# A change to a kernel

A Trainium2 kernel in raw Bass. Each change is traced through the code before it is run; then its result is given, and at the end why.

## The inputs

From the reference program:

~~~python
kernel_name = 'mk_rec_standalone_d1_rec_r8_67ad18'
~~~

The reference program's inputs, by name, type and shape:

~~~text
r_coords: float32 [2048, 10, 2]
r_region_idx: int32 [2048, 10]
r_poi_idx: int32 [2048, 10]
r_car_idx: int32 [2048]
r_week_idx: int32 [2048]
r_time_idx: int32 [2048]
L0_rec_region_tbl: float32 [1250, 8]
L0_rec_poi_tbl: float32 [64, 4]
L0_rec_car_tbl: float32 [62500, 16]
L0_rec_week_tbl: float32 [7, 3]
L0_rec_time_tbl: float32 [1440, 8]
L0_rec_W_rp: float32 [12, 32]
L0_rec_b_rp: float32 [32]
L0_rec_W_co: float32 [2, 8]
L0_rec_b_co: float32 [8]
L0_rec_conv_w: float32 [3, 40, 32]
L0_rec_conv_b: float32 [32]
L0_rec_Wih0: float32 [1024, 59]
L0_rec_Whh0: float32 [1024, 256]
L0_rec_bih0: float32 [1024]
L0_rec_bhh0: float32 [1024]
L0_rec_Wih1: float32 [1024, 256]
L0_rec_Whh1: float32 [1024, 256]
L0_rec_bih1: float32 [1024]
L0_rec_bhh1: float32 [1024]
L0_rec_W1: float32 [256, 512]
L0_rec_b1: float32 [512]
L0_rec_W2: float32 [512, 1024]
L0_rec_b2: float32 [1024]
L0_rec_W3: float32 [1024, 512]
L0_rec_b3: float32 [512]
~~~

## The kernel

This version passes the check below. Parts that the changes do not touch are left out, as marked.

~~~python
from contextlib import ExitStack
import concourse.bass as bass
from concourse import mybir
F32 = mybir.dt.float32
F32R = mybir.dt.float32r
F16 = mybir.dt.float16
BF16 = mybir.dt.bfloat16
I32 = mybir.dt.int32
ALU = mybir.AluOpType
ACT = mybir.ActivationFunctionType
AX = mybir.AxisListType
P = 128
NCOL = 512
GATE_I, GATE_F, GATE_G, GATE_O = range(4)
GATE_ORDER = (GATE_I, GATE_G, GATE_F, GATE_O)
HI, LO = 0, 1
DMA = 16
# ... lines 18 to 22 left out
PAIR = 2
PAIR_WIN = 4
# ... lines 25 to 30 stand in the diff
    def __init__(self, layer, t, counts, bank0, before, slots=None, first=False, last=False, batch=None,
                 x_part=None):
        self.layer, self.t, self.first, self.last = layer, t, first, last
# ... lines 34 to 36 left out
        self.opening = False
        self.follows_opening = False
        self.opens_f = layer == 0 and isinstance(t, int) and t == 1
        self.tile, self.half, self.rec, self.split = counts
        self.bank0 = bank0
        self.before = before
        self.read_slot, self.write_slot = slots if slots else ((t + 1) % 2, t % 2)
        self.gates = [g for g in GATE_ORDER if not (first and g == GATE_F)]
    def place(self, j, g):
        return j * len(self.gates) + self.gates.index(g)
    def bank(self, j, g):
# ... lines 48 to 62 left out
    return Cell(layer, t, base.counts(layer, t), bank0, before, first=(t == 0), last=(layer == 1 and t == last_t),
                batch=base.batch, x_part=x_part)
def opening_cells(steps):
    base = Base(0, steps, plain)
    first = make_cell(base, 0, 0, 0, None, steps - 1)
    first.opening = True
    second = make_cell(base, 0, 1, 6 % 4, (0, base.tile(1)), steps - 1)
    second.x_part = None
    second.follows_opening = True
    return (first, second) + early_cells(base, steps - 1)
def early_cells(base, last_t):
    bank = 14 % 4
# ... lines 75 to 81 left out
    def cell(base, layer, t, bank0, before):
        return "cell", make_cell(base, layer, t, bank0, before, last_t)
# ... lines 84 to 86 left out
        bank = (14 + 6) % 4
# ... lines 88 to 96 left out
            yield "cell", Cell(0, t, (tile + 8, half + 2, rec + 2, half + 2), bank, (1, tile), slots=(odd, even),
                               batch=n, x_part=2)
            yield "cell", Cell(1, None, (tile, half, rec, rec + 2), bank, (0, tile + 16), slots=(even, odd))
# ... lines 100 to 111 left out
        before = (0, base.tiles + tiles)
# ... lines 113 to 133 left out
def build(nc, d):
    B, T, _ = d["r_coords"].shape
    REG, D_REG = d["region_tbl"].shape
    POI, D_POI = d["poi_tbl"].shape
    CAR, D_CAR = d["car_tbl"].shape
    WEEK, D_WEEK = d["week_tbl"].shape
# ... lines 140 to 142 left out
    TAPS, D_NV, D_CONV = d["conv_w"].shape
    D_FEAT = D_REG + D_POI + 2
    D_EMB = D_CAR + D_WEEK + D_TIME
    D_X = D_CONV + D_EMB
    GATES, H = d["Whh0"].shape
    HK = H // P
    M = GATES // P
    D1, D2, D3 = d["W1"].shape[1], d["W2"].shape[1], d["W3"].shape[1]
    K1, K2, O = D1 // P, D2 // P, D3 // P
    STEPS = T - TAPS + 1
    NB = B // NCOL
    GR = NCOL // P
    TT = P // D_CONV
    CH = STEPS // TT
    WIN = (TT + TAPS - 1)
    KF = WIN * D_FEAT
    KP = PAIR_WIN * D_FEAT
    Q = 32
    HALF = NCOL // 2
# ... lines 162 to 167 left out
    with ExitStack() as ctx:
        def sb(name, shape, dt, stack=ctx):
            return stack.enter_context(nc.sbuf_tensor(name, shape, dt))
        def sem(name):
            return ctx.enter_context(nc.semaphore(name))
# ... lines 173 to 182 left out
        feat_t = sb("feat_t", [KF, CH, NCOL], F32)
# ... lines 184 to 189 left out
        emb_in = sb("emb_in", [P, NCOL], F32R)
        wx_rep = sb("wx_rep", [P, M, 7, Q], F32)
        wx = sb("wx", [3 * Q, GATES], F32R)
        we = sb("we", [P, GATES], F32R)
        wh = sb("wh", [P, 3, 2, HK, GATES], F16)
        w_head = sb("w_head", [P, 2, HK, D3], F32R)
# ... lines 196 to 201 left out
        ident = sb("ident", [P, P], F32)
# ... lines 203 to 211 left out
        with ExitStack() as early:
            PAD = (WIN - TAPS) * D_FEAT
            proj_nat = sb("proj_nat", [BIAS_AT + 1, TAPS * D_NV + 1], F32, early)
            proj_t = sb("proj_t", [TAPS * D_NV, PAD + TAPS * D_FEAT + PAD], F32, early)
            proj_bias = sb("proj_bias", [TAPS * D_NV + 1, 1], F32, early)
            conv_w = sb("conv_w", [TAPS * D_NV + 1, TT, D_CONV], F32, early)
# ... lines 218 to 223 stand in the diff
            poi_rest = sb("poi_rest", [P, 2, D_POI], F32, early)
            poi_part = sb("poi_part", [P, 3, D_POI], BF16, early)
            poi_block = sb("poi_block", [P, SIDES, 3, D_POI], BF16, early)
            poi_number = sb("poi_number", [P, 1], F32, early)
# ... lines 228 to 236 left out
        x_in = sb("x_in", [3 * Q, STEPS, NCOL], F32R)
        emb_gates = sb("emb_gates", [P, M, NCOL], F32)
# ... lines 239 to 244 left out
        with ExitStack() as before_layer0:
            w2 = sb("w2", [P, K1, D2], F32, before_layer0)
            w1_nat = sb("w1_nat", [P, HK, D1], F32, before_layer0)
            w1_t = sb("w1_t", [P, K1, H + 1], F32, before_layer0)
# ... lines 249 to 253 left out
        with ExitStack() as before_layer1:
            w_nat.extend(sb(f"w_nat{i}", [P, M, H], F32, before_layer1) for i in (1, 2))
            w12_t = sb("w12_t", [P, K2, H + 1], F32, before_layer1)
        layer_buffers(1)
        with ExitStack() as before_head:
            w3 = sb("w3", [P, K2, D3], F32, before_head)
        h_last = sb("h_last", [P, 2, HK, NCOL], F32R)
        y = sb("y", [P, GR, D3], F32)
        acc = ctx.enter_context(nc.psum_tensor("acc", [P, 4, NCOL], F32))
        aux = ctx.enter_context(nc.psum_tensor("aux", [P, 4, NCOL], F32))
# ... lines 264 to 267 left out
        wx_in = sem("wx_in")
# ... lines 269 to 275 stand in the diff
        zeroed, proj_zeroed, proj_t_zeroed, block_zeroed = (sem("zeroed"), sem("proj_zeroed"), sem("proj_t_zeroed"),
# ... lines 277 to 292 left out
        wh_acc, wh_hi_put, wh_lo_put = sem("wh_acc"), sem("wh_hi_put"), sem("wh_lo_put")
        wx_copied = sem("wx_copied")
        wx_acc, wx_hi_put, wx_lo_put = sem("wx_acc"), sem("wx_hi_put"), sem("wx_lo_put")
        emb_copied = sem("emb_copied")
# ... lines 297 to 303 stand in the diff
        one_ready, head_sum_step, head_bias_acc, head_bias_put = (sem("one_ready"), sem("head_sum_step"),
                                                                  sem("head_bias_acc"), sem("head_bias_put"))
        coords_first_put = sem("coords_first_put")
        first_turned, first_turned_put = sem("first_turned"), sem("first_turned_put")
# ... lines 308 to 314 stand in the diff
        x_put = [sem("x0_put"), sem("x1_put"), sem("x2_put")]
# ... lines 316 to 318 left out
        gate_acc, gate_act = both("gate_acc"), both("gate_act")
        gate_sum = sem("gate_sum")
        ig_done, fc_done, c_done, tanh_c_done = both("ig_done"), both("fc_done"), both("c_done"), both("tanh_c_done")
        h_full_done, h_hi_done, h_done = both("h_full_done"), both("h_hi_done"), both("h_done")
# ... lines 323 to 340 stand in the diff
        def x_count(part, n):
            return ((n * 3 + HALVES_DMAS) * DMA, (n * 3 * (TT - 1) + PAIR * HALVES_DMAS) * DMA,
                    (n + 1) * (3 * TT * DMA))[part]
# ... lines 344 to 352 left out
        def put_x(eng, t, rows, chunk_cols, cols, put):
            for q, part in enumerate((conv_hi, conv_lo, conv_hi)):
                eng.dma_start(x_in[q * Q:(q + 1) * Q, t, cols].bitcast(F32),
                              part[rows, :, :].rearrange("p c n -> p (c n)")[:, chunk_cols].bitcast(F32)
                              ).then_inc(put, DMA)
# ... lines 358 to 365 left out
        def _(sp):
            def load(out, src, loaded):
                sp.dma_start(out, src, allow_slow_non_contiguous=True).then_inc(loaded, DMA)
            def rows_of(k, begin, end):
# ... lines 370 to 382 stand in the diff
                load(proj_nat[row:row + D_REG + D_POI, col:col + D_RP], d["W_rp"], proj_in)
                load(proj_nat[row + D_REG + D_POI:row + D_FEAT, col + D_RP:col + D_NV], d["W_co"], proj_in)
            bias_row = proj_nat[BIAS_AT:BIAS_AT + 1, 0:TAPS * D_NV].rearrange("a (k c) -> a k c", k=TAPS)
            load(bias_row[:, :, 0:D_RP], d["b_rp"].rearrange("(a k c) -> a k c", a=1, k=1)
# ... lines 387 to 433 left out
        def _(pool):
# ... lines 435 to 468 left out
            for n in range(NB):
# ... lines 470 to 523 left out
                else:
                    for c in range(CH):
                        pool.wait_ge(turned[c], n)
                    if n == 1:
                        pool.wait_ge(later_coords_in, DMA)
# ... lines 529 to 533 left out
                    rows = GR * (2 + 2 * WIN)
# ... lines 535 to 542 left out
        def _(act):
            def load(out, src, loaded):
                act.dma_start(out, src, allow_slow_non_contiguous=True).then_inc(loaded, DMA)
# ... lines 546 to 552 stand in the diff
            load(poi_flat[:, :], d["r_poi_idx"][0:NCOL, :].rearrange("b t -> (b t)").rearrange("(r n) -> r n", n=NCOL),
                 poi_flat_in)
            for side in range(SIDES):
                load(poi_tbl[side * POI:(side + 1) * POI, :], d["poi_tbl"], poi_tbl_in)
            def put_proj():
# ... lines 558 to 561 left out
                nc.scalar.copy(proj_bias[:, :], aux[0:TAPS * D_NV + 1, 1, BIAS_AT:BIAS_AT + 1]).then_inc(proj_put, 1)
# ... lines 563 to 568 left out
            def repeat_wx():
                act.wait_ge(wx_scaled, 1)
                for k, first_col, copies, width in ((0, 0, 3, D_CONV), (3, D_CONV, 4, D_EMB)):
                    nc.scalar.copy(wx_rep[:, :, k:k + copies, 0:width],
                                   wx_nat[:, :, first_col:first_col + width].unsqueeze(2)
                                   .to_broadcast([P, M, copies, width])).then_inc(wx_copied, 1)
            def put_w12(m):
                bank = acc[:, (m + 2) % 4, :]
                act.wait_ge(w12_acc, m + 1)
                nc.scalar.copy(w12_t[:, m, :], bank[:, 0:H + 1]).then_inc(w12_put, 1)
# ... lines 579 to 584 left out
            def put_wx_hi():
                for b in range(4):
                    act.wait_ge(wx_acc, b + 1)
                    out, rows = (wx, 3 * Q) if b < 2 else (we, 4 * Q)
                    nc.scalar.copy(out[0:rows, b % 2 * NCOL:(b % 2 + 1) * NCOL], aux[0:rows, WX_BANKS[b], :]
# ... lines 590 to 596 stand in the diff
            def elu_parts(chunk, cols):
                act.wait_ge(conv_acc, chunk + 1)
# ... lines 599 to 604 left out
                nc.scalar.activation(relu_part[:, cols], aux[:, 3, cols], ACT.Relu,
                                     bias=conv_bias[:, 0:1]).then_inc(relu_done, 1)
# ... lines 607 to 609 left out
            def emb_tanhs(n, source):
# ... lines 611 to 614 left out
                nc.scalar.activation(emb_in[:, :], source, ACT.Tanh).then_inc(emb_step, 1)
            def put_emb_gates(n, part):
                for i, (j, g, bank) in enumerate(EMB_PARTS[part]):
                    act.wait_ge(emb_gates_acc, n * M + EMB_BEFORE[part] + i + 1)
                    nc.scalar.copy(emb_gates[:, g * HK + j, :], aux[:, bank, :]).then_inc(emb_gates_put, 1)
            def cell_acts(s):
                layer = s.layer
                for j in range(HK):
                    if layer == 1:
# ... lines 624 to 630 stand in the diff
                            act.wait_ge(gate_acc[layer], count)
                            source = acc[:, s.bank(j, g), :]
                        m = g * HK + j
                        nc.scalar.activation(gates[layer][:, j, g, :], source,
                                             ACT.Tanh if g == GATE_G else ACT.Sigmoid,
                                             bias=gate_bias[:, layer, m:m + 1],
                                             scale=unscale[:, layer, m:m + 1]).then_inc(gate_act[layer], 1)
# ... lines 638 to 643 stand in the diff
                               acc[:, b, :].rearrange("p (k a) -> p k a", k=2)).then_inc(w1_put, 1)
# ... lines 645 to 654 left out
            act.wait_ge(coords_in, DMA)
# ... lines 656 to 659 left out
            put_turned(feat_t[0:KP, 0, :], acc[0:KP, 1, :], first_turned, 1, first_turned_put)
            put_wh_hi(0, 3, 4)
            elu_parts(0, slice(0, HALF))
# ... lines 663 to 678 stand in the diff
            second, *others = others
            cell_acts(second)
# ... lines 681 to 697 left out
        def _(dve):
# ... lines 699 to 703 left out
            nc.vector.memset(one_col[:, :], 1.0).then_inc(one_ready, 1)
# ... lines 705 to 710 stand in the diff
                raw, wrap = idx_raw[k][:, groups, :], idx_wrap[:, groups, :]
                nc.vector.tensor_scalar(wrap, raw, 0.0, float(rows), ALU.is_lt, ALU.mult).then_inc(idx_step, 1)
# ... lines 713 to 717 left out
            def small_indices():
                dve.wait_ge(small_idx_in, 3 * DMA)
# ... lines 720 to 731 left out
            def week_lookup():
                rows = [P, NB * GR, D_WEEK, WEEK]
                dve.wait_ge(small_put, 1)
                dve.wait_ge(week_number_ready, 1)
                nc.vector.tensor_tensor(week_hot[:, :, :], small_idx[:, DAY_AT:DAY_AT + NB * GR].unsqueeze(2)
                                        .to_broadcast([P, NB * GR, WEEK]),
                                        week_number[:, :].unsqueeze(1).to_broadcast([P, NB * GR, WEEK]),
                                        ALU.is_equal).then_inc(week_step, 1)
                dve.wait_ge(week_step, 1)
                dve.wait_ge(week_tbl_in, DMA)
                nc.vector.tensor_tensor(week_part[:, :, :, :], week_hot[:, :, :].unsqueeze(2).to_broadcast(rows),
                                        week_tbl[:, :, :].rearrange("p w d -> p d w").unsqueeze(1).to_broadcast(rows),
                                        ALU.mult).then_inc(week_step, 1)
                dve.wait_ge(week_step, 2)
                nc.vector.tensor_reduce(week_rows[:, :, :], week_part[:, :, :, :], AX.X, ALU.add
                                        ).then_inc(week_put, 1)
            def row_maxima(i):
                dve.wait_ge(w_in[i], DMA)
                nc.vector.tensor_reduce(row_max[:, i, :], w_nat[i][:, :, :], AX.X, ALU.max,
                                        apply_absolute_value=True).then_inc(row_max_done, 1)
# ... lines 752 to 782 left out
            def put_wx_lo():
                for b in range(4):
                    out, rows = (wx, 3 * Q) if b < 2 else (we, 4 * Q)
                    cols = slice(b % 2 * NCOL, (b % 2 + 1) * NCOL)
# ... lines 787 to 798 left out
            def add_biases():
# ... lines 800 to 802 left out
                nc.vector.tensor_copy(b2_col[:, :], aux[:, 3, 4 * M:BIASES]).then_inc(b2_put, 1)
# ... lines 804 to 806 left out
            def add_head_bias():
                dve.wait_ge(w12_put, K2)
                dve.wait_ge(b2_put, 1)
                nc.vector.tensor_tensor(b12[:, :], w12_t[:, :, H], b2_col[:, :], ALU.add).then_inc(b12_ready, 1)
            def sum_head_bias():
                dve.wait_ge(w3_in, DMA)
# ... lines 813 to 815 left out
                for k in range(1, K2):
                    dve.wait_ge(head_sum_step, k)
                    nc.vector.scalar_tensor_tensor(head_sum[:, :], w3[:, k, :], b12[:, k:k + 1], head_sum[:, :],
# ... lines 819 to 825 stand in the diff
                nc.vector.tensor_scalar(poi_wrap[:, :], poi_flat[:, :], 0.0, float(POI), ALU.is_lt, ALU.mult
                                        ).then_inc(poi_step, 1)
                dve.wait_ge(poi_step, 1)
                nc.vector.tensor_tensor(poi_wrap[:, :], poi_wrap[:, :], poi_flat[:, :], ALU.add).then_inc(poi_step, 1)
# ... lines 830 to 839 stand in the diff
            def poi_parts():
                dve.wait_ge(poi_tbl_in, SIDES * DMA)
                rest = poi_tbl
                for k in range(3):
                    nc.vector.tensor_copy(poi_part[:, k, :], rest[:, :] if k == 0 else poi_rest[:, k - 1, :]
                                          ).then_inc(poi_part_put, 1)
                    if k < 2:
                        dve.wait_ge(poi_part_put, k + 1)
                        nc.vector.tensor_tensor(poi_rest[:, k, :], rest[:, :] if k == 0 else poi_rest[:, k - 1, :],
                                                poi_part[:, k, :], ALU.subtract).then_inc(poi_part_step, 1)
                        dve.wait_ge(poi_part_step, k + 1)
                dve.wait_ge(block_zeroed, 1)
                dve.wait_ge(poi_part_put, 3)
                for side in range(SIDES):
                    rows = slice(side * POI, (side + 1) * POI)
                    nc.vector.tensor_copy(poi_block[rows, side, :, :], poi_part[rows, :, :]).then_inc(poi_block_put, 1)
            def put_poi():
                dve.wait_ge(poi_acc, 1)
                rows = aux[:, 2, 0:GR * T * 3 * D_POI].rearrange("p (r s q f) -> p r s q f", s=SIDES, q=3, f=D_POI)
                nc.vector.tensor_copy(poi_sum[:, :, :, :], rows[:, :, :, 2, :]).then_inc(poi_sum_step, 1)
# ... lines 860 to 905 left out
            def update_c(s, layer, j):
                tile = s.tile + j * len(s.gates)
                c = cell_c[layer][:, j, :]
                i_gate, f_gate, g_gate = (gates[layer][:, j, g, :] for g in (GATE_I, GATE_F, GATE_G))
                if layer == 0 and not s.first:
                    if s.opens_f:
                        dve.wait_ge(emb_gates_put, (s.batch + 1) * M)
                    for g in s.gates[0:-1]:
                        add_embeddings(s, j, g)
                dve.wait_ge(gate_act[layer], tile + 2)
                if s.first:
                    nc.vector.tensor_tensor(c, i_gate, g_gate, ALU.mult).then_inc(c_done[layer], 1)
                else:
                    nc.vector.tensor_tensor(ig[:, j, :], i_gate, g_gate, ALU.mult).then_inc(ig_done[layer], 1)
                if not s.first:
                    if layer == 0:
                        add_embeddings(s, j, GATE_O)
                    dve.wait_ge(gate_act[layer], tile + 3)
                    nc.vector.tensor_tensor(c, f_gate, c, ALU.mult).then_inc(fc_done[layer], 1)
                    dve.wait_ge(ig_done[layer], s.rec + (j + 1))
                    dve.wait_ge(fc_done[layer], s.rec + (j + 1))
                    nc.vector.tensor_tensor(c, c, ig[:, j, :], ALU.add).then_inc(c_done[layer], 1)
            def update_h(s, layer, j):
                split = s.split + j
                o_gate, th = gates[layer][:, j, GATE_O, :], tanh_c[layer][:, j, :]
                dve.wait_ge(gate_act[layer], s.tile + (j + 1) * len(s.gates))
                dve.wait_ge(tanh_c_done[layer], s.half + (j + 1))
                if s.last:
                    last = s.batch * HK + j
                    nc.vector.tensor_tensor(h_full[:, j, :], o_gate, th, ALU.mult).then_inc(last_step, 1)
                    dve.wait_ge(last_step, last * 2 + 1)
                    nc.vector.tensor_copy(h_last[:, HI, j, :], h_full[:, j, :]).then_inc(last_step, 1)
                    dve.wait_ge(last_step, last * 2 + 2)
                    nc.vector.tensor_tensor(h_last[:, LO, j, :], h_full[:, j, :], h_last[:, HI, j, :].bitcast(F32),
                                            ALU.subtract).then_inc(h_done[layer], 1)
                    return
                hi = h_part[layer][:, s.write_slot, HI, j, :]
                lo = h_part[layer][:, s.write_slot, LO, j, :]
                nc.vector.tensor_tensor(h_full[:, j, :], o_gate, th, ALU.mult).then_inc(h_full_done[layer], 1)
                nc.vector.tensor_tensor(hi, o_gate, th, ALU.mult).then_inc(h_hi_done[layer], 1)
# ... lines 946 to 951 stand in the diff
                    sums(s, 0)
                    if s.left is not None:
                        update_h(s.left, 1, 1)
                    update_c(s, layer, 0)
                    sums(s, 1)
                    update_c(s, layer, 1)
                    update_h(s, layer, 0)
                    update_h(s, layer, 1)
                elif layer == 0:
                    update_c(s, layer, 0)
                    update_c(s, layer, 1)
                    update_h(s, layer, 0)
                    update_h(s, layer, 1)
                else:
                    update_c(s, layer, 0)
                    update_h(s, layer, 0)
                    update_c(s, layer, 1)
                    if not s.leaves:
                        update_h(s, layer, 1)
# ... lines 971 to 985 stand in the diff
            row_scales(1)
# ... lines 987 to 1007 stand in the diff
            later = slice(GR, NB * GR)
            indices(1, "region", REG, later, (later_idx_in, 2 * DMA))
            cell(third)
# ... lines 1011 to 1016 left out
            dve.wait_ge(b3_in, DMA)
# ... lines 1018 to 1036 left out
                        nc.vector.tensor_tensor(y[:, g, :], aux[:, g, :], b_head[:, :], ALU.add
                                                ).then_inc(y_put, 1)
# ... lines 1039 to 1045 stand in the diff
                    mm = nc.tensor.matmul(acc[:, (m + 2) % 4, 0:H + 1], w2[:, k, m * P:(m + 1) * P], w1_t[:, k, :],
                                          start=(k == 0), stop=(k == K1 - 1))
                mm.then_inc(w12_acc, 1)
            def turn_wh(i, free, begin=0):
                for a, ready in enumerate(free, begin):
                    k, q = QUARTERS[a]
                    if a < 2:
                        pe.wait_ge(w_scaled[i], (a + 1) * (M // 2))
                    pe.wait_ge(*ready)
                    for b in range(4):
                        m = 4 * q + b
                        mm = nc.tensor.transpose(aux[:, WH_BANKS[i][a], b * P:(b + 1) * P],
                                                 w_nat[i][:, m, k * P:(k + 1) * P], ident[:, :])
                    mm.then_inc(wh_acc, 1)
            def turn_wx(free):
                pe.wait_ge(wx_copied, 3)
                for b in range(4):
                    first_copy, copies = (0, 3) if b < 2 else (3, 4)
                    pe.wait_ge(*free[b])
                    for i in range(4):
                        m = b % 2 * 4 + i
                        mm = nc.tensor.transpose(aux[0:copies * Q, WX_BANKS[b], i * P:(i + 1) * P],
# ... lines 1068 to 1074 left out
            def turn_proj():
                rows, cols = BIAS_AT + 1, TAPS * D_NV + 1
# ... lines 1077 to 1083 left out
            def band():
                pe.wait_ge(proj_put, 2)
                pe.wait_ge(conv_w_in, 2 * DMA)
                for s in range(TT):
                    at = PAD - s * D_FEAT
                    mm = nc.tensor.matmul(aux[0:KF, 0, s * D_CONV:(s + 1) * D_CONV], proj_t[:, at:at + KF],
# ... lines 1090 to 1093 left out
            def spread_poi(begin, end):
                pe.wait_ge(poi_spread_ready, 1)
                pe.wait_ge(poi_row_put, 1)
                for i in range(begin, end):
                    if i == 3:
                        pe.wait_ge(small_put, 1)
                    elif i == 4:
                        pe.wait_ge(poi_hot_put, 1)
                    nc.tensor.matmul(spread_bank(i), poi_spread[:, i, :], poi_row[:, :], start=True, stop=True
                                     ).then_inc(poi_spread_acc, 1)
            def poi_rows():
                pe.wait_ge(poi_block_put, SIDES)
                pe.wait_ge(poi_hot_put, POI_PIECES)
                width = SIDES * 3 * D_POI
                for g in range(GR // SIDES):
                    for t in range(T):
                        at = (g * T + t) * width
                        mm = nc.tensor.matmul(aux[:, 2, at:at + width], poi_hot[:, g * P:(g + 1) * P, t],
                                              poi_block[:, :, :, :].rearrange("k s q f -> k (s q f)"),
                                              start=True, stop=True)
# ... lines 1114 to 1122 stand in the diff
            def sum_head_bias():
                pe.wait_ge(one_ready, 1)
                pe.wait_ge(head_sum_step, K2)
                nc.tensor.matmul(aux[:, 0, :], one_col[:, 0:1].to_broadcast([P, P]), head_sum[:, :], start=True,
                                 stop=True).then_inc(head_bias_acc, 1)
            def turn_steps(out, begin, steps, done):
                for g in range(GR):
                    mm = nc.tensor.transpose(out[0:steps * D_FEAT, g * P:(g + 1) * P],
                                             feat[:, g, begin:begin + steps, :].rearrange("p t f -> p (t f)"),
                                             ident[:, :])
                mm.then_inc(done, 1)
            def turn_emb(out):
                for g in range(GR):
                    mm = nc.tensor.transpose(out[:, g * P:(g + 1) * P],
                                             emb[:, g, :, :].rearrange("p q f -> p (q f)"), ident[:, :])
                mm.then_inc(emb_turned, 1)
            def conv_pair(s):
                for half in range(2):
                    mm = nc.tensor.matmul(aux[half * 2 * D_CONV:(half + 1) * 2 * D_CONV, 3, 0:HALF],
                                          conv_band[0:KP, 0:2 * D_CONV], feat_t[0:KP, s, half * HALF:(half + 1) * HALF],
                                          start=True, stop=True)
                mm.then_inc(conv_acc, 1)
            def emb_product(n, part):
                for j, g, bank in EMB_PARTS[part]:
# ... lines 1147 to 1152 stand in the diff
                if s.follows_opening:
                    pe.wait_ge(x_second_put, HALVES_DMAS * DMA)
                if s.x_part is not None:
                    pe.wait_ge(x_put[s.x_part], x_count(s.x_part, s.batch))
                for j in range(HK):
                    for g in s.gates:
                        m = g * HK + j
                        rows = slice(m * P, (m + 1) * P)
# ... lines 1161 to 1176 stand in the diff
                                    pe.wait_ge(h_done[0], s.half + (c + 1))
                                for a, b in ((HI, HI), (HI, LO), (LO, HI)):
                                    mm = nc.tensor.matmul(bank, wh[:, 1, a, c, rows],
# ... lines 1180 to 1182 left out
                        if not s.first:
                            for c in range(HK):
                                if opens:
                                    pe.wait_ge(h_done[layer], s.half + (c - 1 + (ahead if layer == 1 else 0)))
                                for a, b in ((HI, HI), (HI, LO), (LO, HI)):
                                    mm = nc.tensor.matmul(bank, wh[:, own_w, a, c, rows],
                                                          h_part[layer][:, s.read_slot, b, c, :],
                                                          start=False, stop=(c == HK - 1 and a == LO))
                        mm.then_inc(gate_acc[layer], 1)
# ... lines 1192 to 1197 stand in the diff
                    mm = nc.tensor.transpose(acc[:, k // 2, (k % 2 * HK + a) * P:(k % 2 * HK + a + 1) * P],
# ... lines 1199 to 1213 stand in the diff
            turn_proj()
            poi_rows()
            for m in range(6, K2):
# ... lines 1217 to 1221 left out
            for even_odd in range(2):
                pe.wait_ge(rows_first_in[even_odd], 2 * GR * DMA)
            pe.wait_ge(poi_put, SIDES)
            pe.wait_ge(coords_first_put, 1)
            pe.wait_ge(w12_put, K2)
            turn_steps(acc[:, 1, :], 0, PAIR_WIN, first_turned)
            turn_wh(0, [(wh_lo_put, 1)], begin=3)
            pe.wait_ge(first_turned_put, 1)
# ... lines 1230 to 1262 stand in the diff
            pe.wait_ge(wh_lo_put, 12)
            cell(fifth)
            sum_head_bias()
            for stage in stages(pe, NB, STEPS):
# ... lines 1267 to 1277 left out
                elif kind == "emb_gates":
                    n, part = stage[1:]
                    if part == 0:
                        pe.wait_ge(emb_ready, (n + 1) * 2)
                        pe.wait_ge(turned_put[0], n + 1)
                    else:
                        pe.wait_ge(emb_gates_put, n * M + EMB_BEFORE[part])
# ... lines 1285 to 1321 left out
~~~

## The check

Each version is built for the chip and then run in the instruction-level simulator with its race detector on. The run must end, and the outputs must be finite and agree with the reference within bounds. A version can fail by a data race, a semaphore race, a deadlock, NaN or inf, wrong values, a read of memory that it has not written, or a refusal by the build. The simulator fills memory that was never written with NaN and refuses most reads of bytes that still belong to an earlier tile.

## Change 1, to the kernel above

~~~diff
--- before.py
+++ after.py
@@ -25,6 +25,7 @@
 SIDES = 2
 POI_PIECES = 5
 WARM_UP = 8
+W2_PARTS = 4
 CAR_AT, TIME_AT, DAY_AT, SMALL = 0, 32, 64, 96
 BIAS_AT = 64
 class Cell:
@@ -218,6 +219,7 @@
             small_raw = sb("small_raw", [SMALL, P], I32, early)
             small_wrap = sb("small_wrap", [SMALL, P], F32, early)
             small_rows = sb("small_rows", [SMALL, 2], F32, early)
+            b1_nat = sb("b1_nat", [K1, P], F32, early)
             bias_nat = sb("bias_nat", [BIASES, P], F32, early)
             poi_sum = sb("poi_sum", [P, GR // SIDES * T, SIDES, D_POI], F32, early)
             poi_tbl = sb("poi_tbl", [P, D_POI], F32, early)
@@ -269,7 +271,8 @@
         bias_loaded, bias_turned = sem("bias_loaded"), sem("bias_turned")
         proj_in, conv_w_in = sem("proj_in"), sem("conv_w_in")
         week_tbl_in, b1_in = sem("week_tbl_in"), sem("b1_in")
-        w1_in, w2_in, w3_in, b3_in = sem("w1_in"), [sem("w2_in0"), sem("w2_in1")], sem("w3_in"), sem("b3_in")
+        w1_in, w2_in, w3_in, b3_in = (sem("w1_in"), [sem(f"w2_in{i}") for i in range(W2_PARTS)], sem("w3_in"),
+                                       sem("b3_in"))
         rows_first_in = [sem("rows_even_in"), sem("rows_odd_in")]
         rows_in = [sem("rows0_in"), sem("rows1_in")]
         emb_rows_in = sem("emb_rows_in")
@@ -297,7 +300,7 @@
         proj_turned, proj_put = sem("proj_turned"), sem("proj_put")
         band_acc, band_put = sem("band_acc"), sem("band_put")
         conv_bias_acc, conv_bias_put = sem("conv_bias_acc"), sem("conv_bias_put")
-        w1_turned, w1_put = sem("w1_turned"), sem("w1_put")
+        w1_turned, w1_put, b1_turned = sem("w1_turned"), sem("w1_put"), sem("b1_turned")
         w12_acc, w12_put = sem("w12_acc"), sem("w12_put")
         head_acc, head_hi_put, head_low_put = sem("head_acc"), sem("head_hi_put"), sem("head_low_put")
         b12_ready = sem("b12_ready")
@@ -308,7 +311,7 @@
         turned, turned_put = [sem("turned0"), sem("turned1")], [sem("turned0_put"), sem("turned1_put")]
         emb_turned, emb_act, emb_step, emb_ready = sem("emb_turned"), sem("emb_act"), sem("emb_step"), sem("emb_ready")
         emb_gates_acc, emb_gates_put = sem("emb_gates_acc"), sem("emb_gates_put")
-        emb_gates_odd_put = sem("emb_gates_odd_put")
+        emb_gates_f_put = sem("emb_gates_f_put")
         conv_acc = sem("conv_acc")
         relu_done, neg_done, tanh_done = sem("relu_done"), sem("neg_done"), sem("tanh_done")
         elu_step, conv_hi_put, conv_lo_put = sem("elu_step"), sem("conv_hi_put"), sem("conv_lo_put")
@@ -323,18 +326,20 @@
         last_step = sem("last_step")
         y_acc, y_put, y_free, y_out = sem("y_acc"), sem("y_put"), sem("y_free"), sem("y_out")
         ahead = 2
+        OPENING_TILES = 6
         OWN_STEPS = (WIN, T - WIN)
         tables = {"region": d["region_tbl"], "poi": d["poi_tbl"], "car": d["car_tbl"], "time": d["time_tbl"]}
         EMB_PARTS = [[(j, g, i) for i, g in enumerate((GATE_I, GATE_G, GATE_O))] for j in range(HK)]
         EMB_PARTS.append([(j, GATE_F, 2 * j) for j in range(HK)])
         EMB_BEFORE = (0, 3, 6)
-        EMB_FIRST = [(j, g, i % 4) for i, (j, g, _) in enumerate(sum(EMB_PARTS, []))]
+        EMB_FIRST = [(j, g, (0, 2, 3)[i % 3]) for i, (j, g, _) in enumerate(sum(EMB_PARTS, []))]
+        EMB_BY_DVE = EMB_BEFORE[-1]
         QUARTERS = [(k, q) for k in range(HK) for q in range(2)]
         WX_BANKS = (0, 1, 3, 2)
         SPREAD_BANKS = (0, 1, 3, 2, 0)
-        WH_BANKS = ((0, 1, 2, 0), (2, 0, 1, 3), (2, 0, 1, 3))
+        WH_BANKS = ((0, 1, 2, 0), (2, 0, 3, 2), (2, 0, 1, 3))
         acc_read = (gate_sum, gate_act[1])
-        head_bank = (acc[:, 2, :], aux[:, 1, :])
+        head_bank = aux[:, 1, :]
         def spread_bank(i):
             return aux[:, SPREAD_BANKS[i], :]
         HALVES_DMAS = 3 * 2
@@ -370,13 +375,15 @@
                 return d[k].rearrange("(g p) t -> p g t", p=P)[:, begin:end, :]
             load(w1_nat[:, :, :], d["W1"].rearrange("(a p) n -> p a n", p=P), w1_in)
             w2_rows = d["W2"].rearrange("(k p) n -> p k n", p=P)
-            def load_w2(half):
-                cols = slice(half * (D2 // 2), (half + 1) * (D2 // 2))
-                load(w2[:, :, cols], w2_rows[:, :, cols], w2_in[half])
+            def load_w2(part):
+                cols = slice(part * (D2 // W2_PARTS), (part + 1) * (D2 // W2_PARTS))
+                load(w2[:, :, cols], w2_rows[:, :, cols], w2_in[part])
             load_w2(0)
+            load_w2(1)
             load(w_nat[0][:, :, :], d["Whh0"].rearrange("(m p) k -> p m k", p=P), w_in[0])
             load(wx_nat[:, :, 0:D_X], d["Wih0"].rearrange("(m p) k -> p m k", p=P), wx_in)
-            load_w2(1)
+            load_w2(2)
+            load_w2(3)
             sp.wait_ge(proj_zeroed, 2)
             for k in range(TAPS):
                 row, col = k * D_FEAT, k * D_NV
@@ -546,7 +553,7 @@
             nc.scalar.preload_act_table(ACT.Sigmoid)
             load(idx_raw["region"][:, 0:GR, :], d["r_region_idx"].rearrange("(g p) t -> p g t", p=P)[:, 0:GR, :],
                  first_idx_in)
-            load(w1_t[:, :, H], d["b1"].rearrange("(k p) -> p k", p=P), b1_in)
+            load(b1_nat[:, :], d["b1"].rearrange("(k p) -> k p", p=P), b1_in)
             act.wait_ge(small_zeroed, 1)
             for k, at in (("car", CAR_AT), ("time", TIME_AT), ("week", DAY_AT)):
                 load(small_raw[at:at + NB * GR, :], d[f"r_{k}_idx"].rearrange("(g p) -> g p", p=P), small_idx_in)
@@ -590,7 +597,7 @@
                                    ).then_inc(wx_hi_put, 1)
             def put_head_hi(a):
                 act.wait_ge(head_acc, a + 1)
-                nc.scalar.copy(w_head[:, HI, a, :], head_bank[a]).then_inc(head_hi_put, 1)
+                nc.scalar.copy(w_head[:, HI, a, :], head_bank).then_inc(head_hi_put, 1)
             def put_turned(out, source, ready, count, put):
                 act.wait_ge(ready, count)
                 nc.scalar.copy(out, source).then_inc(put, 1)
@@ -624,7 +631,7 @@
                         act.wait_ge(h_done[1], ahead + s.half + j - 1)
                     for g in s.gates:
                         count = s.tile + s.place(j, g) + 1
-                        if layer == 0:
+                        if layer == 0 and not s.opening:
                             act.wait_ge(gate_sum, count)
                             source = gates[0][:, j, g, :]
                         else:
@@ -638,6 +645,8 @@
                     act.wait_ge(c_done[layer], s.half + j + 1)
                     nc.scalar.activation(tanh_c[layer][:, j, :], cell_c[layer][:, j, :], ACT.Tanh
                                          ).then_inc(tanh_c_done[layer], 1)
+            act.wait_ge(b1_turned, 1)
+            nc.scalar.copy(w1_t[:, :, H], aux[:, 3, 0:K1]).then_inc(w1_put, 1)
             for b in range(2):
                 act.wait_ge(w1_turned, b + 1)
                 nc.scalar.copy(w1_t[:, 2 * b:2 * b + 2, 0:H],
@@ -663,16 +672,15 @@
             scale_rows(1)
             put_wh_hi(1)
             emb_tanhs(0, acc[:, 0, :])
-            for i in range(0, M, 2):
-                if i == 4:
-                    put_head_hi(0)
-                j, g, bank = EMB_FIRST[i]
-                act.wait_ge(emb_gates_acc, i + 1)
-                nc.scalar.copy(emb_gates[:, g * HK + j, :], aux[:, bank, :]).then_inc(emb_gates_put, 2)
+            put_head_hi(0)
             act.wait_ge(bias_ready, 1)
             first, *others = opening_cells(STEPS)
             cell_acts(first)
-            put_turned(feat_t[0:KP, 1, :], aux[0:KP, 2, :], turned[0], 1, turned_put[0])
+            put_turned(feat_t[0:KP, 1, :], acc[0:KP, 3, :], turned[0], 1, turned_put[0])
+            for i in range(EMB_BY_DVE, M):
+                j, g, bank = EMB_FIRST[i]
+                act.wait_ge(emb_gates_acc, i + 1)
+                nc.scalar.copy(emb_gates[:, g * HK + j, :], aux[:, bank, :]).then_inc(emb_gates_f_put, 1)
             put_head_hi(1)
             elu_parts(1, slice(0, HALF))
             scale_rows(2)
@@ -705,6 +713,7 @@
             for at, rows in ((CAR_AT, CAR), (TIME_AT, TIME), (DAY_AT, WEEK)):
                 nc.vector.memset(small_rows[at:at + Q, 0:1], float(rows)).then_inc(small_step, 1)
                 nc.vector.memset(small_rows[at:at + Q, 1:2], float(rows - 1)).then_inc(small_step, 1)
+            dve.sem_inc(gate_sum, OPENING_TILES)
             dve.sem_inc(y_free, 1)
             def indices(i, k, rows, groups, loaded):
                 dve.wait_ge(*loaded)
@@ -819,7 +828,7 @@
                                                    ALU.mult, ALU.add).then_inc(head_sum_step, 1)
             def put_head_lo(a):
                 dve.wait_ge(head_hi_put, a + 1)
-                nc.vector.tensor_tensor(w_head[:, LO, a, :], head_bank[a], w_head[:, HI, a, :].bitcast(F32),
+                nc.vector.tensor_tensor(w_head[:, LO, a, :], head_bank, w_head[:, HI, a, :].bitcast(F32),
                                         ALU.subtract).then_inc(head_low_put, 1)
             def poi_indices():
                 dve.wait_ge(poi_flat_in, DMA)
@@ -830,10 +839,10 @@
                 dve.wait_ge(poi_step, 2)
                 nc.vector.tensor_scalar(poi_row[:, :], poi_wrap[:, :], 0.0, float(POI - 1), ALU.max, ALU.min
                                         ).then_inc(poi_row_put, 1)
-            def poi_one_hot():
+            def poi_one_hot(begin, end):
                 dve.wait_ge(number_ready, SIDES)
                 columns = poi_hot[:, :, :].rearrange("p b t -> p (b t)")
-                for i in range(POI_PIECES):
+                for i in range(begin, end):
                     dve.wait_ge(poi_spread_acc, i + 1)
                     nc.vector.tensor_scalar(columns[:, i * NCOL:(i + 1) * NCOL], spread_bank(i), poi_number[:, 0:1], None,
                                             ALU.is_equal).then_inc(poi_hot_put, 1)
@@ -946,6 +955,12 @@
                 dve.wait_ge(h_full_done[layer], split + 1)
                 dve.wait_ge(h_hi_done[layer], split + 1)
                 nc.vector.tensor_tensor(lo, h_full[:, j, :], hi, ALU.subtract).then_inc(h_done[layer], 1)
+            def copy_emb_gates(begin, end):
+                for i in range(begin, end):
+                    j, g, bank = EMB_FIRST[i]
+                    dve.wait_ge(emb_gates_acc, i + 1)
+                    nc.vector.tensor_copy(emb_gates[:, g * HK + j, :], aux[:, bank, :]
+                                          ).then_inc(emb_gates_put, 1 if i + 1 < EMB_BY_DVE else M - i)
             def cell(s):
                 layer = s.layer
                 if s.first and layer == 0:
@@ -971,15 +986,15 @@
             indices(0, "region", REG, slice(0, GR), (first_idx_in, DMA))
             small_indices()
             poi_indices()
-            poi_parts()
             row_maxima(0)
             row_scales(0)
             put_small()
             scale_wx()
-            poi_one_hot()
-            week_lookup()
+            poi_one_hot(0, 3)
+            poi_parts()
+            poi_one_hot(3, POI_PIECES)
+            row_maxima(1)
             put_poi()
-            row_maxima(1)
             row_maxima(2)
             put_band()
             put_conv_bias()
@@ -987,21 +1002,23 @@
             add_biases()
             put_wx_lo()
             put_wh_lo(0)
+            week_lookup()
             elu(0, slice(0, HALF), (0, slice(0, HALF)), ())
             put_wh_lo(1)
             split_emb(0)
-            for i in range(1, M, 2):
-                if i == 5:
-                    put_head_lo(0)
-                j, g, bank = EMB_FIRST[i]
-                dve.wait_ge(emb_gates_acc, i + 1)
-                nc.vector.tensor_copy(emb_gates[:, g * HK + j, :], aux[:, bank, :]).then_inc(emb_gates_odd_put, 1)
+            put_head_lo(0)
             first, second, third, fourth, fifth = opening_cells(STEPS)
-            dve.wait_ge(emb_gates_odd_put, M // 2)
-            cell(first)
+            update_c(first, 0, 0)
+            copy_emb_gates(0, 2)
+            update_c(first, 0, 1)
+            copy_emb_gates(2, 4)
+            update_h(first, 0, 0)
+            copy_emb_gates(4, EMB_BY_DVE)
+            update_h(first, 0, 1)
             add_head_bias()
             put_head_lo(1)
             elu(1, slice(0, HALF), (0, slice(HALF, NCOL)), ())
+            dve.wait_ge(emb_gates_f_put, M - EMB_BY_DVE)
             cell(second)
             put_wh_lo(2)
             dve.wait_ge(x_second_put, HALVES_DMAS * DMA)
@@ -1039,7 +1056,7 @@
         @block.tensor
         def _(pe):
             def product_w12(m):
-                pe.wait_ge(w2_in[m // 4], DMA)
+                pe.wait_ge(w2_in[m * W2_PARTS // K2], DMA)
                 if m >= 4:
                     pe.wait_ge(w12_put, m - 3)
                 for k in range(K1):
@@ -1114,9 +1131,11 @@
                 mm.then_inc(poi_acc, 1)
             def product_head(a, begin=0, end=K2):
                 pe.wait_ge(w3_in, DMA)
-                pe.wait_ge(w12_put, K2) if a == 0 else pe.wait_ge(emb_gates_odd_put, 3)
+                if begin == 0:
+                    pe.wait_ge(wh_lo_put, 2) if a == 0 else pe.wait_ge(head_low_put, 1)
+                pe.wait_ge(w12_put, K2)
                 for k in range(begin, end):
-                    mm = nc.tensor.matmul(head_bank[a], w12_t[:, k, a * P:(a + 1) * P], w3[:, k, :],
+                    mm = nc.tensor.matmul(head_bank, w12_t[:, k, a * P:(a + 1) * P], w3[:, k, :],
                                           start=(k == 0), stop=(k == K2 - 1))
                 if end == K2:
                     mm.then_inc(head_acc, 1)
@@ -1147,6 +1166,13 @@
                     m = g * HK + j
                     nc.tensor.matmul(aux[:, bank, :], we[:, m * P:(m + 1) * P], emb_in[:, :],
                                      start=True, stop=True).then_inc(emb_gates_acc, 1)
+            def emb_products_first(begin, end):
+                for i in range(begin, end):
+                    j, g, bank = EMB_FIRST[i]
+                    pe.wait_ge(*((wh_lo_put, (6, 8, 7)[i]) if i < 3 else (emb_gates_put, i - 2)))
+                    m = g * HK + j
+                    nc.tensor.matmul(aux[:, bank, :], we[:, m * P:(m + 1) * P], emb_in[:, :],
+                                     start=True, stop=True).then_inc(emb_gates_acc, 1)
             def cell(s):
                 layer = s.layer
                 own_w = 2 * layer
@@ -1161,16 +1187,21 @@
                         bank = acc[:, s.bank(j, g), :]
                         place = s.place(j, g)
                         opens = place == 0
-                        if place >= 4:
+                        if s.opening:
+                            if place >= 4:
+                                pe.wait_ge(gate_act[0], place - 3)
+                        elif s.follows_opening and place < 4:
+                            pe.wait_ge(gate_act[0], place + 3)
+                        elif place >= 4:
                             pe.wait_ge(acc_read[layer], s.tile + (place - 3))
-                        elif s.opening:
-                            if place == HK:
-                                pe.wait_ge(head_low_put, 1)
                         else:
                             before_layer, before_end = s.before
                             pe.wait_ge(acc_read[before_layer], before_end + (place - 3))
                         if layer == 0:
-                            mm = nc.tensor.matmul(bank, wx[:, rows], x_in[:, s.t, :], start=True, stop=s.first)
+                            mm = nc.tensor.matmul(bank, wx[:, rows], x_in[:, s.t, :], start=True,
+                                                  stop=s.first and not s.opening)
+                            if s.opening:
+                                mm = nc.tensor.matmul(bank, we[:, rows], emb_in[:, :], start=False, stop=True)
                         else:
                             for c in range(HK):
                                 if opens:
@@ -1192,6 +1223,8 @@
             pe.wait_ge(ident_ready, 1)
             for _ in range(WARM_UP):
                 nc.tensor.matmul(aux[:, 2, 0:P], ident[:, :], ident[:, :], start=True, stop=True)
+            pe.wait_ge(b1_in, DMA)
+            nc.tensor.transpose(aux[:, 3, 0:K1], b1_nat[:, :], ident[0:K1, 0:K1]).then_inc(b1_turned, 1)
             pe.wait_ge(w1_in, DMA)
             for k in range(K1):
                 for a in range(HK):
@@ -1199,15 +1232,14 @@
                                              w1_nat[:, a, k * P:(k + 1) * P], ident[:, :])
                 if k % 2 == 1:
                     mm.then_inc(w1_turned, 1)
-            pe.wait_ge(w1_put, 2)
-            pe.wait_ge(b1_in, DMA)
+            pe.wait_ge(w1_put, 3)
             product_w12(0)
             turn_small()
             product_w12(1)
-            spread_poi(0, 4)
+            spread_poi(0, 3)
             product_w12(2)
             product_w12(3)
-            spread_poi(4, POI_PIECES)
+            spread_poi(3, POI_PIECES)
             product_w12(4)
             product_w12(5)
             pe.wait_ge(poi_hot_put, POI_PIECES)
@@ -1230,33 +1262,27 @@
             pe.wait_ge(wx_lo_put, 3)
             conv_pair(0)
             product_head(0, 0, K2 // 2)
-            turn_wh(1, [(wh_lo_put, 3), (wh_lo_put, 4), (wh_lo_put, 2), (relu_done, 1)])
+            turn_wh(1, [(wh_lo_put, 3), (wh_lo_put, 4), (relu_done, 1), (wh_lo_put, 5)])
             pe.wait_ge(emb_copied, 1)
             turn_emb(acc[:, 0, :])
             product_head(0, K2 // 2, K2)
+            first, second, *others = opening_cells(STEPS)
             pe.wait_ge(emb_ready, 2)
-            for i, (j, g, bank) in enumerate(EMB_FIRST):
-                if i < 4:
-                    pe.wait_ge(wh_lo_put, (6, 7, 5, 8)[i])
-                elif i % 2 == 0:
-                    pe.wait_ge(emb_gates_put, i - 2)
-                else:
-                    pe.wait_ge(emb_gates_odd_put, (i - 3) // 2)
-                m = g * HK + j
-                nc.tensor.matmul(aux[:, bank, :], we[:, m * P:(m + 1) * P], emb_in[:, :],
-                                 start=True, stop=True).then_inc(emb_gates_acc, 1)
-            first, second, *others = opening_cells(STEPS)
             cell(first)
-            product_head(1, 0, K2 // 2)
+            emb_products_first(0, 3)
+            product_head(1, 0, 2)
+            emb_products_first(3, 6)
+            product_head(1, 2, 4)
             pe.wait_ge(rows_in[0], rows_count(0, 0))
+            pe.wait_ge(gate_act[0], 4)
+            turn_steps(acc[:, 3, :], PAIR, PAIR_WIN, turned[0])
+            emb_products_first(6, M)
+            product_head(1, 4, K2)
+            pe.wait_ge(turned_put[0], 1)
             pe.wait_ge(emb_gates_put, M)
-            turn_steps(aux[:, 2, :], PAIR, PAIR_WIN, turned[0])
-            product_head(1, K2 // 2, K2)
-            pe.wait_ge(turned_put[0], 1)
-            pe.wait_ge(emb_gates_odd_put, M // 2)
             conv_pair(1)
             cell(second)
-            turn_wh(2, [(emb_gates_put, M), (emb_gates_put, 6), (head_low_put, HK), (relu_done, 2)])
+            turn_wh(2, [(emb_gates_put, 5), (emb_gates_f_put, 1), (head_low_put, HK), (relu_done, 2)])
             third, fourth, fifth = others
             cell(third)
             cell(fourth)
~~~

### Trace

1. Hunks in order.
- `W2_PARTS = 4`; new SBUF `b1_nat [K1,P]`; four `w2_in` semaphores; new `b1_turned`; `emb_gates_odd_put` becomes `emb_gates_f_put`.
- `OPENING_TILES = 6`. `EMB_FIRST` banks become (0,2,3)[i%3]. `WH_BANKS[1]` becomes (2,0,3,2). `head_bank` is aux bank 1 for both halves.
- SP: W2 is loaded in four column parts. ACT: b1 is loaded naturally, and the H column of `w1_t` is copied from aux bank 3.
- ACT: opening cell gates read acc directly; `put_turned` reads acc bank 3; F embedding gates are copied after the first cell.
- DVE: `sem_inc(gate_sum, 6)`; `poi_parts`, `week_lookup` and `row_maxima(1)` move; `copy_emb_gates` interleaves with the first cell.
- PE: b1 transpose, new waits in `product_head`, `emb_products_first`, the embedding product inside the opening cell, new order and `turn_wh` waits.

2. Sizes. `QUARTERS` with HK=2 gives M=8. The transposes over `k // 2` with two ACT copies give K1=4. `m // 4` over two W2 halves gives K2=8. Product m now waits `w2_in[m*4//8]` = part m//2; each part is 256 columns, which is blocks 2p and 2p+1. Correct for m=0, 5 and 7.

3. b1. PE waits `ident_ready` and `b1_in`, then transposes [4,128] into `aux[:, 3, 0:4]` with a 4x4 identity, fp32 throughout. ACT waits `b1_turned`, writes `w1_t[:, :, H]`, and raises `w1_put` to 1; the two W1 copies make 3. PE waits `w1_put` 3 before `product_w12(0)`. Is aux bank 3 reused too early, by `spread_poi` i=2? That also follows `w1_put` 3. `b1_nat` costs 512 bytes per partition, small growth. The ACT load is issued before ACT's wait, so there is no cycle.

4. POI order. DVE: `put_small`, one-hot 0..2, `poi_parts`, one-hot 3..4. PE: spreads 0..2, products 2 and 3, spreads 3 and 4. Spread 3 (bank 2) waits `small_put`, already raised; spread 4 (bank 0) waits `poi_hot_put` 1, raised by piece 0. PE's `poi_rows` waits `poi_block_put`, now later but without needing PE's rows. `row_maxima(1)` waits only on `w_in[1]`; the gate on that load is left out.

5. `week_lookup` moves behind `put_wh_lo(0)`. Its own waits are absolute counts of its own semaphore, so the move does not disturb them. Could a `week_put` consumer hold back something that `put_wh_lo(0)` needs? PE needs `rows_first_in` before `turn_wh(0)` quarter 3. The Pool lines with the gathers and the consumer are left out, so no fault can be shown. `turn_emb` waits `emb_copied` only after `turn_wh(1)`, whose waits for `wh_lo_put` 3 and 4 and `relu_done` 1 do not need week data.

6. Banks of `turn_wh(1)`. Quarter 0 uses bank 2, last held by wh0 quarter 2, `wh_lo_put` 3. Quarter 1 uses bank 0, wh0 quarter 3, count 4. Quarter 2 uses bank 3 after conv, `relu_done` 1. Quarter 3 reuses bank 2 and waits 5, the low copy of its own quarter 0. That copy needs only quarter 0, already issued, plus DVE's `elu(0)`, fed by the earlier `conv_pair(0)`. No cycle.

7. Head bank. `product_head(0,0,4)` waits `wh_lo_put` 2, which frees bank 1 from wh0 quarter 1. Does anything break the accumulation before k=4..7? The work between is in aux 2,0,3,2 and acc 0; on trn2 the Trainium skill's PSUM page has `first_mm` clear bits only in its own bank. Head 1 waits `head_low_put` 1; the low copy waited for the high copy, so both readers are finished. Its three pieces are separated by banks 0,2,3 and acc 3.

8. Opening cell on PE. Places 0..5 use acc banks 0,1,2,3,0,1. Places 0..3 have no wait. Bank 0 held `turn_emb`, covered by `emb_ready` 2; bank 1 by `first_turned_put`; banks 2 and 3 by `w12_put` 8, the old head use being gone. Places 4 and 5 wait `gate_act` 1 and 2, the ACT reads of places 0 and 1. The x product has start=True, the `we` product start=False: one group in one bank, summing what `gate_sum` used to form. Is `we` complete? `emb_ready` comes from `split_emb`, after all four DVE low puts.

9. First embedding products. i=0 bank 0 waits `wh_lo_put` 6 (quarter 1); i=1 bank 2 waits 8 (quarter 3); i=2 bank 3 waits 7 (quarter 2). i=3..7 wait `emb_gates_put` 1..5, the copy of product i-3 each time. DVE adds 1 five times and 3 at i=5, total 8.

10. Progress. DVE `update_c(first,0,0)` needs `gate_act` 2. Copies 0,1 let PE do i=3,4. `update_c(…,1)` needs `gate_act` 5, after ACT's tanh with `c_done` 1. Copies 2,3 need acc 4; i=3 waits put 1 only. `update_h(…,0)`, copies 4,5 (i=5 waits put 3) and `update_h(…,1)` follow. PE's acc bank 3 transpose waits `gate_act` 4, place 3's read. i=6,7 wait 4,5. ACT then copies F gates at acc 7 and 8. No ring of waits.

11. `conv_pair(1)` writes aux bank 3, last read by copy i=5; `emb_gates_put` 8 covers it. Second cell: bank0=2, places 0..3 in banks 2,3,0,1 wait `gate_act` 3,4,5,6: first-cell places 2,3,4,5. Bank 3 also held the turned steps; `turned_put[0]` 1 is waited. Places 4 up wait `gate_sum` 7 up, where the preset 6 alone never suffices. The preset and the sums are both DVE's, in order.

12. `turn_wh(2)` quarter 0 uses bank 2 and waits `(emb_gates_put, 5)`, which covers only i=4. i=7 also used bank 2 and ACT reads it. Is that read unordered? `cell(second)` place 4 waits `gate_sum` 7; that sum is issued after `dve.wait_ge(emb_gates_f_put, M - EMB_BY_DVE)`, count 2. PE therefore reaches `turn_wh(2)` only after both F copies. Quarter 1 (bank 0, i=6) has `emb_gates_f_put` 1; bank 1 has `head_low_put` 2; bank 3 has `relu_done` 2.

13. Readers of `emb_gates`: DVE waits the F copies explicitly, and `opens_f` waits `emb_gates_put` 8 for its own. Batch 1's ACT increments come after PE has passed the wait at 8, so counts do not mix.

14. Every printed bank reuse closes. The riskiest new access is `turn_wh(2)` into aux bank 2 against ACT's copy i=7, closed by the second cell's `gate_sum` 7 behind DVE's `emb_gates_f_put` wait. The residual risk lies in left-out Pool and load lines around `week_put` and `w_in[1]`. The forecast is a pass.

Verdict before the run: it passes the check (chance of passing: 83 in 100).

### Result

The version passed the check.

## Why change 1 passed

A near version failed with a data race:

~~~text
PsumBankConflict: PSUM bank conflict (core 0): PE WRITE(aux) and the earlier DVE READ(aux) both use PSUM bank 7, partitions 0-31, and nothing orders them: the earlier instruction is DVE instruction #91 and engine PE is only synchronized with DVE instructions through #90.
Prior Instruction I-2739 : DVE TensorCopy out=[dt.float32@emb_gates_set+3584:[[4096, 128], [1, 512]]] in=[dt.float32@aux_set+1536:[[2048, 128], [1, 512]]]  update:S[emb_gates_put]+=3
[cut]
~~~

From that version to this one:

~~~diff
--- before.py
+++ after.py
@@ -1280,4 +1280,5 @@
             product_head(1, 4, K2)
             pe.wait_ge(turned_put[0], 1)
+            pe.wait_ge(emb_gates_put, M)
             conv_pair(1)
             cell(second)
~~~

The tightest spot is aux bank 3 ahead of `conv_pair(1)`. `EMB_FIRST` now uses banks (0,2,3)[i%3], so product i=5 lands in bank 3. DVE copies it in `copy_emb_gates(4, EMB_BY_DVE)`, with increment `M - i` = 3, taking `emb_gates_put` from 5 to 8. `conv_pair(1)` then writes bank 3.

PE's other waits do not cover that copy. The products i=6 and i=7 wait for counts 4 and 5, which copies 0 to 4 supply. `turned_put[0]` comes from ACT. Only `pe.wait_ge(emb_gates_put, M)` requires 8, hence copy 5.

The near version lacks just this line, and its message fits: DVE #91 reads `aux_set+1536` (3 × 512, bank 3 of aux) into `emb_gates_set+3584` (slot 7, j=1, GATE_O), with `+=3`, while PE is synchronized only through #90. That the PE write is `conv_pair(1)` is likely, since the message names no PE instruction. The old code had both `pe.wait_ge(emb_gates_put, M)` and `pe.wait_ge(emb_gates_odd_put, M // 2)` before this call.

The deciding rule is that two engines touching one PSUM bank and quadrant must be ordered. It comes from the message and from the Trainium skill's PSUM page, which calls such an overlap a hardware error.

The trace in hindsight. The forecast was right. Step 11 decided it: bank 3 was "last read by copy i=5; `emb_gates_put` 8 covers it", exactly the pair in the near version's message.

Step 4 is false in "waits `small_put`, already raised". PE's earlier waits include `poi_row_put`, which DVE raises before `put_small()`; the wait itself does the ordering.

Step 5 is false in "Its own waits are absolute counts of its own semaphore". `week_lookup` also waits on `small_put`, `week_number_ready` and `week_tbl_in`.

Step 6 is too narrow in "That copy needs only quarter 0, already issued, plus DVE's `elu(0)`": in DVE's order `week_lookup()` now also stands between `put_wh_lo(0)` and `put_wh_lo(1)`, so that low copy needs its waits as well.

Step 14 ranked `turn_wh(2)` riskiest; its closure through `gate_sum` 7 recounts correctly.

Steps 4 and 5 left doubts on left-out lines, the `w_in[1]` load and the `week_put` consumer; the pass settles those for the simulator.

To carry over. When a change reassigns PSUM banks and moves evacuation copies between engines, take the last reader of each bank before its next PE write and check that a count PE has awaited by then cannot be reached before that reader has finished.
